# A change to a kernel

A Trainium2 kernel in raw Bass. Each change is traced through the code before it is run; then its result is given, and at the end why.

## The inputs

From the reference program:

~~~python
kernel_name = 'mk_gnn_preln_d2_gnn_r64_707eb5'
~~~

The reference program's inputs, by name, type and shape:

~~~text
x: float32 [100000, 32]
src: int32 [50000]
dst: int32 [50000]
edge_attr_2: float32 [50000, 2]
L0_gnn_weight: float32 [9, 32, 32]
L0_gnn_root_w: float32 [32, 32]
L0_gnn_root_b: float32 [32]
L1_gnn_W_gat: float32 [32, 256]
L1_gnn_att_src: float32 [8, 32]
L1_gnn_att_dst: float32 [8, 32]
L1_gnn_bias_gat: float32 [32]
L1_gnn_w1: float32 [32, 128]
L1_gnn_b1: float32 [128]
L1_gnn_w2: float32 [128, 32]
L1_gnn_b2: float32 [32]
L1_gnn_g1: float32 [32]
L1_gnn_be1: float32 [32]
L1_gnn_g2: float32 [32]
L1_gnn_be2: float32 [32]
~~~

## The kernel

This version passes the check below. Parts that the changes do not touch are left out, as marked.

~~~python
import concourse.bass as bass
from concourse import mybir
from concourse.alu_op_type import AluOpType as ALU
from contextlib import ExitStack
F32 = mybir.dt.float32
I32 = mybir.dt.int32
ACT = mybir.ActivationFunctionType
AX = mybir.AxisListType
N, E, F, H, HID, KS = 100000, 50000, 32, 8, 128, 9
P = 125
TN = N // P
NB, NJ, CE = 5, 5, 16
SE = NJ * CE
TE = NB * SE
NC = NB * NJ
CN = TN // NC
W = CE * F
G = CE // 4
GF = 4 * F
WT = G * P
EPS = 1e-5
SLOPE = 0.2
DMAS = 16 * CE
N_BOOT = 6 * 4 + 2 + 2 + 2 + 4
HALVES = 2 * NJ
UNIT_AT = (0, 1, 3, 4, 6, 7, 9)
UNIT_AT_D = (0, 1, 2)
NU, ND = len(UNIT_AT), len(UNIT_AT_D)
SLOTS = NU + ND
assert NB * SLOTS * CE == TN and SLOTS == 2 * NJ
CREDIT = 4
class Uses:
    def __init__(self, depth=1):
        self.depth, self.base, self.n = depth, 0, 0
    def next(self):
        self.at = self.base + self.n
        self.room = self.at + CREDIT - min(self.n, self.depth - 1)
        bank = self.n % self.depth
        self.n += 1
        return self.at, bank
    def loop(self, b, per):
        self.first = self.base + self.n
        self.base, self.n = self.first + b * per, 0
    def end(self, times, per):
        assert self.n == per, (self.n, per)
        self.base, self.n = self.first + times * per, 0
    def restart(self):
        self.base, self.n = self.base + self.n, 0
DIFF_T = (0, 3, 0, 3, 0)
NORMED = (2, 0)
HE = (0, 3, 4, 0, 3)
B_USES = dict(t=3 * NU + 5 * NJ, c=3 * NU + 4 * NJ, f=4 * NU, n=3 * NU + 2 * NJ)
D_USES = dict(t=2 * NJ + 3 * ND, c=2 * NJ + 3 * ND, f=4 * ND, n=NJ + 3 * ND)
def node_stages(starts, waves, w):
    at = {}
    for stage, lag in (("n3", 2), ("n2", 1), ("n1", 0)):
        for u, start in enumerate(starts):
            if (start + lag) % waves == w:
                at[stage] = (u, start + lag >= waves)
    return at
def turn(h, first=False, last=False):
    at = node_stages(UNIT_AT, HALVES, h)
    for stage, lag in ((("e3", 1), ("e1", 0)) if h % 2 == 0 else (("e4", 1), ("e2", 0))):
        at[stage] = ((h // 2 - lag) % NJ, h // 2 < lag)
    return {stage: (n, back) for stage, (n, back) in at.items() if not (first and back or last and not back)}
def gnn_program(nc, x, src, dst, edge_attr, w0, root_w, root_b, w_gat, att_src, att_dst, bias_gat,
                w1, b1, w2, b2, g1, be1, g2, be2, out):
    x1_table = nc.dram_tensor("x1_table", [N, F], F32, kind="Internal").ap()
    x1_plain = nc.dram_tensor("x1_plain", [P, TN * F], F32, kind="Internal").ap()
    x1_dst = nc.dram_tensor("x1_dst", [NC, P, W], F32, kind="Internal").ap()
    base_dst = nc.dram_tensor("base_dst", [NC, P, W], F32, kind="Internal").ap()
    x_rows = x.rearrange("(p t) f -> p (t f)", p=P)
    x1_rows = x1_table[0:N, :].rearrange("(p t) f -> p (t f)", p=P)
    out_rows = out.rearrange("(p t) f -> p (t f)", p=P)
    edge_slots = lambda a: a.rearrange("(b p s) -> p b s", b=NB, p=P)
    with ExitStack() as ctx:
        sb = lambda name, shape, dt=F32: ctx.enter_context(nc.sbuf_tensor(name, shape, dt))
        ps = lambda name: ctx.enter_context(nc.psum_tensor(name, [128, 512], F32))
        sem = lambda name: ctx.enter_context(nc.semaphore(name))
        region1 = sb("region1", [128, TE * F])
        region2 = sb("region2", [128, TE * F])
        msgs = diff = region1
        beta = region2[:, 0:H * TE]
        self_logit = region2[:, H * TE:2 * H * TE]
        denom = region2[:, 2 * H * TE:3 * H * TE]
        masked = region2[:, 3 * H * TE:4 * H * TE]
        weighted = region2[:, 3 * H * TE:3 * H * TE + 2048]
        flat2 = lambda at, n: region2[:, 2 * H * TE + at * W:2 * H * TE + (at + n) * W].rearrange("p (k w) -> p k w", w=W)
        rows_out, base_out, spare = flat2(0, NJ), flat2(NJ, 2), flat2(NJ + 2, 3)
        basis = region2[:, 0:TE * KS]
        products = region2[:, TE * KS:TE * KS + 2 * KS * GF]
        w0_bd = region2[:, 5904:5904 + KS * GF]
        attr = region1[:, 0:800]
        hats = region1[:, 800:3200]
# ... lines 95 to 97 left out
        row_i = region1[0:1, 6500:6500 + 2 * NB * P].bitcast(I32)
        dst_i = region1[:, 7800:7800 + TE].bitcast(I32)
        dst_f = region1[:, 8200:8200 + TE]
        att = region1[:, 8600:8600 + 2 * H * F].rearrange("p (k c) -> p k c", k=2)
        gat = region1[:, 9200:9200 + H * F]
        ring = sb("ring", [128, NJ, W])
        index = sb("index", [128, NJ, CE], I32)
        index_out = sb("index_out", [128, NJ, CE], I32)
        nodes = sb("nodes", [128, NJ, 2 * W])
        xT = sb("xT", [128, 3, WT]); hT = sb("hT", [128, 5, WT])
        sq = sb("sq", [128, 4, W]); hrow = sb("hrow", [128, 4, W])
        var = sb("var", [128, 5, CE]); std = sb("std", [128, 5, CE]); rstd = sb("rstd", [128, 5, CE])
        hid = sb("hid", [128, 4, WT])
        stage = sb("stage", [128, W])
        ident = sb("ident", [128, 128]); ident_bias = sb("ident_bias", [128, 128]); center = sb("center", [128, GF])
        root_bd = sb("root_bd", [128, GF])
        gat_bd = sb("gat_bd", [128, H * GF])
        base_bd = sb("base_bd", [128, GF])
        att_vec = sb("att_vec", [128, 2 * H])
        att_bd = sb("att_bd", [128, 4, 2 * H]); src_bd = sb("src_bd", [128, 4, H])
# ... lines 118 to 121 left out
        g2_b = sb("g2_b", [128, F]); be2_b = sb("be2_b", [128, F])
        cont = sb("cont", [128, TE]); cont_next = sb("cont_next", [128, TE])
        head = sb("head", [128, TE]); tail = sb("tail", [128, TE])
        degree = sb("degree", [128, TE])
        scatter_to = sb("scatter_to", [128, TE], I32)
        row_cont = sb("row_cont", [33, NB * P]); row_pass = sb("row_pass", [33, NB * P])
        row_pass_back = sb("row_pass_back", [33, NB * P])
        tails = sb("tails", [128, 2 * NB * (F + 1)]); tails_row = sb("tails_row", [33, 1 + P])
        carry_in = sb("carry_in", [33, P]); carry_row = sb("carry_row", [128, P]); carry_last = sb("carry_last", [33, 1])
        carry = sb("carry", [128, 2 * NB * (F + 1)])
        next_i = sb("next_i", [128, NB], I32)
        a_ends, a_in = region2[0:F + 1, 0:1 + 2 * NB * P], region2[0:F + 1, 1280:1280 + NB * P]
        a_carry = region2[0:F + 1, 1920:1920 + NB * P], region2[0:F + 1, 2560:2560 + NB * P]
        flat = nodes[0:H, :, :].rearrange("p j w -> p (j w)")
        s_ends, s_in, s_carry = flat[:, 0:1 + 2 * NB * P], (flat[:, 1280:1280 + NB * P], flat[:, 1920:1920 + NB * P]), \
            (flat[:, 2560:2560 + NB * P], flat[:, 3200:3200 + NB * P])
        T = [ps(f"T{i}") for i in range(2)]
        C = [ps(f"C{i}") for i in range(2)]
        V = [ps(f"V{i}") for i in range(4)]
        VE = [V[0], V[1], C[1], T[1]]
        edges_in = sem("edges_in"); ends_in = sem("ends_in")
        boot_dma = sem("boot_dma"); boot_pool = sem("boot_pool"); boot_dve = sem("boot_dve")
        boot_pe = sem("boot_pe"); boot_act = sem("boot_act")
        ring_dma = [sem(f"ring_dma{j}") for j in range(NJ)]
        index_in = [sem(f"index_in{j}") for j in range(NJ)]
        ring_used = sem("ring_used")
        ring_filled = sem("ring_filled")
        nodes_in = [sem(f"nodes_in{j}") for j in range(NJ)]
        nodes_ready = sem("nodes_ready")
        base_ready = sem("base_ready")
        rows_used = sem("rows_used")
        nodes_out = [sem(f"nodes_out{j}") for j in range(NJ)]
        unit_in = [sem(f"unit_in{k}") for k in range(SLOTS)]
        unit_out = [sem(f"unit_out{k}") for k in range(SLOTS)]
        unit_done = sem("unit_done")
        x1_ready = sem("x1_ready")
# ... lines 158 to 177 left out
        normed = lambda k: unit(hrow, k) if k < 4 else unit(spare, 1)
        summed = unit(spare, 2)
        place = lambda k: nodes[0:P, k // 2, k % 2 * W:(k % 2 + 1) * W]
        BOOT = 0
        @block.sync
        def _(sp):
            n = [0]
            def load(to, frm, done=None, **kw):
                sp.dma_start(to, frm, **kw).then_inc(done or boot_dma, 16)
                n[0] += done is None
            def index_load(of, b, j, done):
                if done is not None:
                    sp.wait_ge(ring_dma[j], done)
                rows = of.rearrange("(b p j s) -> b p j s", b=NB, p=P, j=NJ)
                sp.dma_start(index[0:P, j, :], rows[b, :, j, :] if isinstance(b, int) else rows[bass.ds(b, 1), :, j, :]).then_inc(index_in[j], 16)
            for j in range(NJ):
                index_load(src, 0, j, None)
            load(dst_i[0:P, :].rearrange("p (b s) -> p b s", b=NB), edge_slots(dst), edges_in)
            load(attr[0:P, :].rearrange("p (b s) -> p b s", b=NB), edge_attr.rearrange("(b p s) a -> p b (s a)", b=NB, p=P), edges_in)
            for j in range(NJ):
                sp.dma_start(nodes[0:P, j, :], x_rows[:, j * 2 * W:(j + 1) * 2 * W]).then_inc(nodes_in[j], 16)
            sp.wait_ge(boot_dve, 1)
            ends = dst.rearrange("(c s) -> s c", s=SE)
            load(row_i[0:1, 0:NB * P], ends[0:1, :], ends_in, allow_slow_non_contiguous=True)
            load(row_i[0:1, NB * P:2 * NB * P], ends[SE - 1:SE, :], ends_in, allow_slow_non_contiguous=True)
            first = ends[0, :].rearrange("(b p) -> p b", b=NB)
            load(next_i[0:P - 1, :], first[1:P, :], ends_in, allow_slow_non_contiguous=True)
            load(next_i[P - 1:P, 0:NB - 1], first[0:1, 1:NB], ends_in, allow_slow_non_contiguous=True)
            sp.wait_ge(boot_pool, 3)
            for t in range(4):
                q = slice(t * F, (t + 1) * F)
                load(w0_bd[q, :].rearrange("f (k t o) -> f k t o", k=KS, t=4)[:, :, t, :], w0.rearrange("k f o -> f k o"))
                load(root_bd[q, q], root_w)
                load(gat[q, :], w_gat)
                load(w1_q[q, t, :], w1)
                load(cols[q, 1:2], g1.rearrange("(f a) -> f a", a=1))
                load(cols[q, 2:3], be1.rearrange("(f a) -> f a", a=1))
            load(cols[:, 0:1], b1.rearrange("(f a) -> f a", a=1))
            load(w2_c[:, :], w2)
            for k, v in enumerate((att_src, att_dst)):
                load(att[:, k, :], v.rearrange("(a h) f -> a (h f)", a=1).to_broadcast([128, H * F]))
            for k, v in enumerate((g2, be2)):
                load((g2_b, be2_b)[k][0:P, :], v.rearrange("(a f) -> a f", a=1).to_broadcast([P, F]))
            for k, v in enumerate((bias_gat, b2)):
                load(bias_row[0:1, k, 0:F], v.rearrange("(a f) -> a f", a=1))
            load(nodes[P:P + 1, :, :].rearrange("a j (s f) -> a (j s) f", f=F),
                 root_b.rearrange("(a b f) -> a b f", a=1, b=1).to_broadcast([1, NJ * 2 * CE, F]))
            load(ring[P:P + 1, :, :].rearrange("a j (s f) -> a (j s) f", f=F),
                 root_b.rearrange("(a b f) -> a b f", a=1, b=1).to_broadcast([1, NJ * CE, F]))
            assert n[0] == N_BOOT, n[0]
            def a_chunk(b, j, more):
                c = b * NJ + j
                index_load(src if more else dst, b + 1 if more else 0, j, (b + 1) * DMAS)
                sp.wait_ge(nodes_ready, c + 1)
                for to in (x1_rows, x1_plain):
                    sp.dma_start(to[:, bass.ds(c * 2 * W, 2 * W)], nodes[0:P, j, :]).then_inc(nodes_out[j], 16)
                if more:
                    sp.wait_ge(nodes_out[j], (b + 1) * 32)
                    sp.dma_start(nodes[0:P, j, :], x_rows[:, bass.ds((c + NJ) * 2 * W, 2 * W)]).then_inc(nodes_in[j], 16)
            sp.wait_ge(boot_dve, 2)
            with sp.Fori(0, NB - 1) as b:
                for j in range(NJ):
                    a_chunk(b, j, True)
            for j in range(NJ):
                a_chunk(NB - 1, j, False)
            def unit_load(u, k):
                sp.dma_start(place(k), x1_plain[:, bass.ds(u * W, W)]).then_inc(unit_in[k], 16)
            def unit_store(u, k, count):
                sp.wait_ge(unit_done, count)
                sp.dma_start(out_rows[:, bass.ds(u * W, W)], place(k)).then_inc(unit_out[k], 16)
# ... lines 248 to 253 left out
            def b_turn(b, h, at, more):
# ... lines 255 to 264 left out
                if "e2" in at:
                    j = at["e2"][0]
                    sp.wait_ge(x1_ready, b * NJ + j + 1)
                    sp.dma_start(x1_dst[bass.ds(b * NJ + j, 1), :, :].rearrange("a p w -> (a p) w"), unit(rows_out, j)).then_inc(x1_saved[j], 16)
                if "e4" in at:
                    j, back = at["e4"]
# ... lines 271 to 278 left out
            for h in range(HALVES):
                b_turn(NB - 1, h, turn(h), False)
            for h in range(2):
                b_turn(NB, h, turn(h, last=True), False)
            def d_turn(b, w, more):
                if more:
                    index_load(src, b + 1, w, (2 * NB + b + 1) * DMAS)
                at = node_stages(UNIT_AT_D, NJ, w)
                if "n3" in at:
                    u, k = at["n3"][0], NU + at["n3"][0]
                    unit_store(NB * NU + b * ND + u, k, NB * NU + b * ND + u + 1)
                    if more:
                        sp.wait_ge(unit_out[k], (b + 1) * 16)
                        unit_load(NB * NU + (b + 1) * ND + u, k)
# ... lines 293 to 295 left out
            for w in range(NJ):
                d_turn(NB - 1, w, False)
            def e_load(c, j):
                sp.dma_start(nodes[0:P, j, 0:W], x1_dst[bass.ds(c, 1), :, :].rearrange("a p w -> (a p) w")).then_inc(nodes_in[j], 16)
                sp.dma_start(nodes[0:P, j, W:2 * W], base_dst[bass.ds(c, 1), :, :].rearrange("a p w -> (a p) w")).then_inc(nodes_in[j], 16)
# ... lines 301 to 313 left out
            for j in range(NJ):
                sp.wait_ge(ring_dma[j], 4 * NB * DMAS)
        @block.gpsimd
        def _(pool):
            pool.memset(ident[:, :], 0.0).then_inc(boot_pe, 1)
            pool.memset(w0_bd[:, :], 0.0).then_inc(boot_pool, 1)
            pool.memset(root_bd[:, :], 0.0).then_inc(boot_pool, 1)
            pool.memset(w1_q[:, :, :], 0.0).then_inc(boot_pool, 1)
            pool.wait_ge(boot_pe, 1)
            pool.affine_select(out=ident[:, :], in_=ident[:, :], compare_op=ALU.not_equal, fill=1.0, base=0,
                               pattern=[[-1, 128]], channel_multiplier=1).then_inc(boot_pool, 1)
            pool.wait_ge(boot_pool, 4)
            pool.affine_select(out=ident_bias[:, :], in_=ident[:, :], compare_op=ALU.is_gt, fill=1.0, base=P,
                               pattern=[[0, 128]], channel_multiplier=-1).then_inc(boot_pool, 1)
            pool.iota(scatter_to[:, :], pattern=[[P * SE, NB], [1, SE]], base=N, channel_multiplier=SE).then_inc(boot_pool, 1)
            last_row = pool.to_reg(N - 1)
            def gather(table, j):
                pool.sem_inc(cleared, 1)
                for s in range(CE):
                    pool.indirect_dma_start(
                        out=ring[0:P, j, s * F:(s + 1) * F], out_offset=None, in_=table,
                        in_offset=bass.IndirectOffsetOnAxis(ap=index[0:P, j, s:s + 1], axis=0)).then_inc(ring_dma[j], 16)
            def gather_phase(table, phase, used):
                with pool.Fori(0, NB) as b:
                    for j in range(NJ):
                        pool.wait_ge(index_in[j], 16 * NB * phase + 16 * (b + 1))
                        pool.wait_ge(ring_used, NC * used + b * NJ + j + 1)
                        gather(table, j)
            gather_phase(x[:, :], 0, 0)
            def gather_dst(b, j):
                pool.wait_ge(index_in[j], 16 * NB + 16 * (b + 1))
                pool.wait_ge(ring_used, NC + b * NJ + j + 1)
                gather(x[:, :], j)
            def scatter_x1(c, j):
                pool.wait_ge(x1_ready, c + 1)
                pool.sem_inc(cleared, 1)
                for s in range(CE):
                    pool.indirect_dma_start(
                        out=x1_table[:, :], out_offset=bass.IndirectOffsetOnAxis(ap=index_out[0:P, j, s:s + 1], axis=0),
                        in_=rows_out[0:P, j, s * F:(s + 1) * F], in_offset=None,
                        bounds_check=last_row, oob_is_err=False).then_inc(rows_landed[j], 16)
            for j in range(NJ):
                gather_dst(0, j)
            for j in range(NJ):
                pool.wait_ge(nodes_out[j], NB * 32)
            with pool.Fori(0, NB - 1) as b:
                for j in range(NJ):
                    scatter_x1(b * NJ + j, j)
                    gather_dst(b + 1, j)
            for j in range(NJ):
                scatter_x1((NB - 1) * NJ + j, j)
            for j in range(NJ):
                pool.wait_ge(rows_landed[j], NB * DMAS)
            gather_phase(x1_table[0:N, :], 2, 2)
            for k in range(SLOTS):
                pool.wait_ge(unit_out[k], 16 * NB)
            with pool.Fori(0, NB) as b:
                for j in range(NJ):
                    pool.wait_ge(ring_filled, b * NJ + j + 1)
                    pool.sem_inc(cleared, 1)
                    for s in range(CE):
                        pool.indirect_dma_start(
                            out=out[:, :], out_offset=bass.IndirectOffsetOnAxis(ap=index_out[0:P, j, s:s + 1], axis=0),
                            in_=ring[0:P, j, s * F:(s + 1) * F], in_offset=None,
                            bounds_check=last_row, oob_is_err=False).then_inc(ring_dma[j], 16)
        @block.tensor
        def _(pe):
            tq, cq, vq, fq = Uses(2), Uses(2), Uses(4), Uses(4)
            mm = nc.tensor.matmul
            pe.sem_inc(ring_used, NJ)
            def transpose(rows, then=None):
                at, bank = tq.next()
                pe.wait_ge(t_done, tq.room)
                for g in range(G):
                    i = nc.tensor.transpose(T[bank][:, g * P:(g + 1) * P], rows[:, g * GF:(g + 1) * GF], ident[0:P, 0:P])
                    i.then_inc(t_ready, 1) if g == G - 1 else None
                return at
            def product(cols_T, right, n=GF, bias=None, plus=None, t_at=None, frees=None):
                at, bank = cq.next()
                pe.wait_ge(c_done, cq.room)
# ... lines 394 to 408 left out
            for m in range(2):
                for q, (lo, hi) in enumerate(((0, 4 * P), (4 * P, NB * P))):
                    to = V[1][0:33, m * 128:m * 128 + P] if q else V[2 * m][0:33, 0:4 * P]
                    mm(to, ones[0:1, 0:33], row_s[0:1, m * NB * P + lo:m * NB * P + hi],
                       start=True, stop=True).then_inc(boot_pe, 1)
            pe.wait_ge(boot_dma, 16 * N_BOOT)
            nc.tensor.transpose(V[3][:, 256:256 + GF], root_bd[:, :], ident[:, :]).then_inc(boot_pe, 1)
            pe.wait_ge(t_done, CREDIT)
            def hidden(nT, quarters=range(4)):
                for t in quarters:
                    at, bank = fq.next()
                    pe.wait_ge(f_done, fq.room)
                    mm(V[4 - fq.depth + bank][:, 0:WT], w1_q[:, t, :], nT, start=True, stop=True).then_inc(f_ready, 1)
            def back_product(nT):
                at, bank = cq.next()
                pe.wait_ge(c_done, cq.room)
                mm(C[bank][0:P, :], ones[:, 0:P], bias_row[:, 1, :], start=True, stop=True, skip_group_check=True)
                for g in range(G):
                    mm(C[bank][0:P, g * GF:(g + 1) * GF], nT[:, g * P:(g + 1) * P], center[:, :], start=False, stop=True, skip_group_check=True)
                for t in range(4):
                    pe.wait_ge(f_done, fq.at - 3 + t + 1 + CREDIT)
                    for g in range(G):
                        i = mm(C[bank][0:P, (4 * g + t) * F:(4 * g + t + 1) * F], hid[:, t, g * P:(g + 1) * P], w2_c[:, :],
                               start=False, stop=True, skip_group_check=True)
                i.then_inc(c_ready, 1)
            def to_T(cols_T, right, t_at, bias=None, plus=None):
                at, bank = tq.next()
                pe.wait_ge(t_done, tq.room)
                pe.wait_ge(t_done, t_at + 1 + CREDIT)
                if plus is not None:
                    mm(T[bank][0:P, :], ident_bias[0:P + 1, 0:P], plus, start=True, stop=True, skip_group_check=True)
                else:
                    mm(T[bank][0:P, :], ones[:, 0:P], bias_row[:, bias, :], start=True, stop=True, skip_group_check=True)
                for g in range(G):
                    i = mm(T[bank][0:P, g * GF:(g + 1) * GF], cols_T[:, g * P:(g + 1) * P], right, start=False, stop=True, skip_group_check=True)
                i.then_inc(t_ready, 1)
            def values(j, g, pieces):
                for q in pieces:
                    at, bank = vq.next()
                    pe.wait_ge(v_done, vq.room)
                    mm(V[bank][0:P, 0:3 * GF], hT[:, HE[j], g * P:(g + 1) * P], w0_bd[:, q * 3 * GF:(q + 1) * 3 * GF],
                       start=True, stop=True).then_inc(v_ready, 1)
            st_t, st = {}, {}
            def a_wave(jx, jh, jv, b):
                h, old = {}, st_t.get("h0")
                def rows_T(k):
                    if jh is not None:
                        pe.wait_ge(c_done, st[k] + 1 + CREDIT)
                        h[k] = transpose(unit(hrow, k))
                def center_rows(k):
                    if jx is not None:
                        if k == 0:
                            pe.wait_ge(ring_dma[jx], (b + 1) * DMAS)
                        if k == 1:
                            pe.wait_ge(nodes_in[jx], (b + 1) * 16)
                        t = transpose(unit(ring, jx) if k == 0 else nodes[0:P, jx, (k - 1) * W:k * W])
                        return t
                def centred(k, t):
                    if jx is not None:
                        st[k] = product(xT[:, k, :], center[:, :], t_at=t, frees=ring_used if k == 0 else None)
                def dense(k):
                    if jh is not None:
                        to_T(hT[:, k, :], root_bd[:, :], h[k], plus=nodes[0:P + 1, jh, (k - 1) * W:k * W])
                def weigh(g, *pieces):
                    if jv is not None:
                        if g == 0 and pieces[0] == 0:
                            pe.wait_ge(t_done, old + 1 + CREDIT)
                        values(jv, g, pieces)
# ... lines 477 to 492 left out
                if jh is not None:
                    st_t["h0"] = h[0]
            def a_block(b, first, last=False):
                for w in range(2 if last else NJ):
                    if first and w == 1:
                        pe.wait_ge(boot_dve, 4)
                    a_wave(None if last else w, None if first and w == 0 or last and w == 1 else (w - 1) % NJ,
                           None if first and w < 2 else (w - 2) % NJ, b)
# ... lines 501 to 526 left out
            def b_turn(b, at):
# ... lines 528 to 546 left out
                if "e1" in at:
                    j = at["e1"][0]
                    pe.wait_ge(ring_dma[j], (NB + b + 1) * DMAS)
                    t["e1"] = transpose(unit(ring, j))
                if "e2" in at:
# ... lines 552 to 584 left out
            for h in range(2):
                b_turn(NB, turn(h, last=True))
            def d_turn(b, w, first=False, last=False):
                at = {} if last else node_stages(UNIT_AT_D, NJ, w)
                t = {}
# ... lines 590 to 603 left out
                if not last:
                    pe.wait_ge(ring_dma[w], (2 * NB + b + 1) * DMAS)
                    t["d1"] = transpose(unit(ring, w))
                if not first:
# ... lines 608 to 650 left out
            def x_rows(j, c):
                pe.wait_ge(stage_ready, c + 1)
                st["x"] = transpose(stage[0:P, :])
            def x_values(j, g):
                if g == 0:
                    pe.wait_ge(t_done, st["x"] + 1 + CREDIT)
                for q in range(2):
                    at, bank = vq.next()
                    pe.wait_ge(v_done, vq.room)
                    mm(VE[bank][0:P, :], hT[:, DIFF_T[j], g * P:(g + 1) * P], gat_bd[:, q * 512:(q + 1) * 512],
                       start=True, stop=True).then_inc(v_ready, 1)
# ... lines 662 to 705 left out
        def _(act):
# ... lines 707 to 710 left out
            def evac(to, rows=128, width=WT, func=ACT.Copy, **kw):
                at, bank = tq.next()
                act.wait_ge(t_ready, at + 1)
                nc.scalar.activation(to, T[bank][0:rows, 0:width], func, **kw).then_inc(t_done, 1)
            def square(k, rows=None):
                if rows is None:
                    at, bank = cq.next()
                    act.wait_ge(c_ready, at + 1)
                    rows = C[bank][0:P, :]
                nc.scalar.activation(squares(k), rows, ACT.Square).then_inc(sq_ready, 1)
            def root(k):
                at, _ = nq.next()
                act.wait_ge(var_ready, at + 1)
                nc.scalar.activation(unit(std, k), unit(var, k), ACT.Sqrt, scale=1.0 / F, bias=cols[0:P, 3:4]).then_inc(std_ready, 1)
            def hidden(quarters=range(4)):
                for t in quarters:
                    at, bank = fq.next()
                    act.wait_ge(f_ready, at + 1)
                    nc.scalar.activation(hid[:, t, :], V[4 - fq.depth + bank][:, 0:WT], ACT.Relu, bias=cols[:, 0:1]).then_inc(f_done, 1)
            def affine():
                evac(xT[:, 2, :], func=ACT.Identity, scale=cols[:, 1:2], bias=cols[:, 2:3])
            def a_wave(jx, jh):
                x, h = jx is not None, jh is not None
                if h: evac(hT[:, HE[jh], :]); evac(hT[:, 1, :]); root(2)
                if x: evac(xT[:, 0, :]); square(0)
                if h: evac(nodes[0:P, jh, 0:W], rows=P, width=W); evac(hT[:, 2, :])
                if x: root(0); evac(xT[:, 1, :]); square(1)
                if h:
                    evac(nodes[0:P, jh, W:2 * W], rows=P, width=W)
                    act.wait_ge(t_done, tq.at + 1 + CREDIT)
                    act.sem_inc(nodes_ready, 1)
                if x: root(1); evac(xT[:, 2, :]); square(2)
            def a_block(first, last=False):
                for w in range(2 if last else NJ):
                    a_wave(None if last else w, None if first and w == 0 or last and w == 1 else (w - 1) % NJ)
# ... lines 746 to 794 left out
            for h in range(2):
                b_turn(NB, turn(h, last=True))
            def d_turn(w, first=False, last=False):
                at = {} if last else node_stages(UNIT_AT_D, NJ, w)
                if "n3" in at: affine()
# ... lines 800 to 823 left out
            for m in range(2):
                if m == 1:
                    for k in range(2):
                        half = beta[0:P, k * H * TE // 2:(k + 1) * H * TE // 2]
                        act.wait_ge(exp_in, k + 1)
                        nc.scalar.activation(half, half, ACT.Exp).then_inc(exp_ready, 1)
# ... lines 830 to 835 left out
            def x_stage(c):
                nc.scalar.activation(stage[0:P, :], diff[0:P, bass.ds(c * W, W)], ACT.Copy).then_inc(stage_ready, 1)
# ... lines 838 to 864 left out
                e_block(b + 1, b)
                tq.end(NB - 1, 2 * NJ + 2); cq.end(NB - 1, NJ); fq.end(NB - 1, 4 * NJ); nq.end(NB - 1, 2 * NJ)
            e_block(None, NB - 1)
        @block.vector
        def _(dve):
            v = nc.vector
            steps = Uses()
            R = NB * P
            tq, cq, vq, nq, rq = Uses(2), Uses(2), Uses(4), Uses(), Uses(2)
            slots = lambda a: a.rearrange("p (s f) -> p s f", f=F)
            wide = lambda a: a.unsqueeze(2).to_broadcast([P, CE, F])
            def step(i):
                at, _ = steps.next()
                i.then_inc(dve_step, 1)
                dve.wait_ge(dve_step, at + 1)
            dve.sem_inc(c_done, CREDIT)
            dve.sem_inc(v_done, CREDIT)
            dve.sem_inc(msgs_done, CREDIT)
            v.memset(cols[:, 3:4], EPS)
            v.memset(bias_row[:, :, :], 0.0)
            v.memset(next_i[:, :], -1).then_inc(boot_dve, 1)
            for a, value in ((ones, 1.0), (gat_bd, 0.0), (center, 0.0), (att_bd, 0.0), (src_bd, 0.0),
                             (cont, 0.0), (cont_next, 0.0), (row_cont, 0.0), (row_pass, 0.0),
                             (row_pass_back, 0.0), (tails_row, 0.0), (carry_last, 0.0), (tails, 0.0), (carry_row, 0.0)):
                i = v.memset(a[:, :] if len(a.shape) == 2 else a[:, :, :], value)
            step(i)
            for t in range(4):
                q = slice(t * F, (t + 1) * F)
                i = v.memset(center[q, q], 1.0 / F)
            step(i)
            dve.wait_ge(boot_pool, 6)
# ... lines 896 to 900 left out
            hat = hats[0:P, :].rearrange("p (k t a) -> p a k t", a=2, k=3)
            of = lambda k: hats[0:P, k * 2 * TE:(k + 1) * 2 * TE]
            step(v.tensor_scalar(u, u, 1.0, 0.0, ALU.min, ALU.max))
            v.tensor_scalar(of(0), u, -2.0, 1.0, ALU.mult, ALU.add)
# ... lines 905 to 909 left out
            step(v.tensor_scalar(of(1), of(1), -2.0, 1.0, ALU.mult, ALU.add))
            for k in range(KS):
                i = v.tensor_tensor(basis[0:P, :].rearrange("p (g k t) -> p g k t", k=KS, t=4)[:, :, k, :],
                                    hat[:, 0, k // 3, :].rearrange("p (g t) -> p g t", t=4),
                                    hat[:, 1, k % 3, :].rearrange("p (g t) -> p g t", t=4), ALU.mult)
# ... lines 915 to 920 left out
            v.tensor_tensor(blocks(cont_next)[:, :, 0:SE - 1], *same, ALU.is_equal)
            v.tensor_tensor(blocks(head), d, d[:, :, 0:1].to_broadcast([P, NB, SE]), ALU.is_equal)
            v.tensor_tensor(blocks(tail), d, d[:, :, SE - 1:SE].to_broadcast([P, NB, SE]), ALU.is_equal)
            nxt, on, past = hrow[0:P, 0, 0:NB], hrow[0:P, 1, 0:TE], hrow[0:P, 2, 0:TE]
            v.tensor_copy(nxt, next_i[0:P, :])
            step(v.tensor_copy(past, scatter_to[0:P, :]))
# ... lines 927 to 940 left out
            v.tensor_tensor(row_pass_back[:, 0:R - 1], row_cont[:, 1:R], whole[:, 1:R], ALU.mult)
            dve.wait_ge(boot_dma, 16 * N_BOOT)
            dve.wait_ge(boot_pe, 6)
            step(v.tensor_copy(root_bd[:, :], V[3][:, 256:256 + GF]))
            dve.sem_inc(boot_dve, 2)
            def spread(k):
                at, _ = nq.next()
                dve.wait_ge(sq_ready, at + 1)
                v.tensor_reduce(unit(var, k), slots(squares(k)), AX.X, ALU.add).then_inc(var_ready, 1)
                return at
            def scale_of(k, at):
                dve.wait_ge(std_ready, at + 1)
                step(v.reciprocal(unit(rstd, k), unit(std, k)))
            def bank_ready():
                at, bank = cq.next()
                dve.wait_ge(c_ready, at + 1)
                return at, C[bank][0:P, :]
            def relu_rows(k, at):
                _, rows = bank_ready()
                scale_of(k, at)
                v.scalar_tensor_tensor(out=slots(normed(k)), in0=slots(rows), scalar=0.0, in1=wide(unit(rstd, k)),
                                       op0=ALU.max, op1=ALU.mult).then_inc(c_done, 1)
            def rows_over_std(k, at):
                at_c, rows = bank_ready()
                scale_of(k, at)
                v.tensor_tensor(slots(unit(hrow, k)), slots(rows), wide(unit(rstd, k)), ALU.mult).then_inc(c_done, 1)
                return at_c
            def scan_block(rows, b):
                here = bass.ds(b * SE, SE)
                feature = rows[0:P, :].rearrange("p (t f) -> p t f", f=F)
                dve.wait_ge(msgs_done, rq.at + 1 + CREDIT)
                for f in range(F):
                    i = v.tensor_tensor_scan(feature[:, here, f], cont[0:P, here], feature[:, here, f], 0.0, ALU.mult, ALU.add)
                step(i)
                return feature
            def total_block(b):
                here = slice(b * SE, (b + 1) * SE)
                feature = msgs[0:P, :].rearrange("p (t f) -> p t f", f=F)[:, here, :]
                on = cont_next[0:P, here]
                step(v.scalar_tensor_tensor(out=feature, in0=on.unsqueeze(2).to_broadcast([P, SE, F]), scalar=-1.0, in1=feature,
                                            op0=ALU.add, op1=ALU.mult))
                for f in range(F):
                    i = v.tensor_tensor_scan(feature[:, ::-1, f], on[:, ::-1], feature[:, ::-1, f], 0.0, ALU.mult, ALU.add)
                step(i)
# ... lines 985 to 1017 left out
            def a_wave(x, cv):
                pending = []
                def products_of(g):
                    rq.next()
                    dve.wait_ge(msgs_done, rq.room)
                    for q in range(3):
                        at, bank = vq.next()
                        dve.wait_ge(v_ready, at + 1)
                        to = (g % 2) * KS * GF + q * 3 * GF
                        v.tensor_tensor(products[0:P, to:to + 3 * GF].rearrange("p (k o) -> p k o", o=F),
                                        V[bank][0:P, 0:3 * GF].rearrange("p (k o) -> p k o", o=F),
                                        basis[0:P, bass.ds((cv * G + g) * 4 * KS + q * 12, 12)].unsqueeze(2).to_broadcast([P, 12, F]),
                                        ALU.mult).then_inc(v_done, 1)
                    pending.append((g, at))
                def sum_of():
                    g, at = pending.pop(0)
                    dve.wait_ge(v_done, at + 1 + CREDIT)
                    v.tensor_reduce(msgs[0:P, bass.ds(cv * W + g * GF, GF)],
                                    products[0:P, (g % 2) * KS * GF:(g % 2 + 1) * KS * GF].rearrange("p (k c) -> p c k", k=KS),
                                    AX.X, ALU.add).then_inc(msgs_done, 1)
# ... lines 1038 to 1048 left out
                if back: sum_of()
            def a_block(b, first, last=False):
                for w in range(2 if last else NJ):
                    a_wave(not last, None if first and w < 2 else b * NJ + w - 2)
                    if first and w == 0:
                        make_weights()
                    if w == 1 and not first:
                        scan_block(msgs, b - 1)
                    if (w == 3 or last and w == 1) and not first:
                        total_block(b - 1)
# ... lines 1059 to 1094 left out
            def finish_rows(x1_part, to, at, signal):
                at_c = rows_over_std(3, at)
                v.tensor_tensor(slots(x1_part), slots(x1_part), be2_b[0:P, :].unsqueeze(1).to_broadcast([P, CE, F]), ALU.add)
                dve.wait_ge(c_done, at_c + 1 + CREDIT)
                step(v.tensor_tensor(slots(unit(hrow, 3)), slots(unit(hrow, 3)), g2_b[0:P, :].unsqueeze(1).to_broadcast([P, CE, F]), ALU.mult))
                v.tensor_tensor(to, x1_part, unit(hrow, 3), ALU.add).then_inc(signal, 1)
            heads_of = lambda a: a[0:P, :].rearrange("p (h t) -> p h t", h=H)
            def logits_dst(c):
                now = bass.ds(c * CE, CE)
                _, rows = bank_ready()
                logits = rows[:, 0:2 * H * CE].rearrange("p (s h) -> p h s", h=2 * H)
                step(v.tensor_copy(heads_of(beta)[:, :, now], logits[:, H:2 * H, :]))
                own = heads_of(self_logit)[:, :, now]
                v.tensor_tensor(own, logits[:, 0:H, :], heads_of(beta)[:, :, now], ALU.add).then_inc(c_done, 1)
                dve.wait_ge(c_done, cq.at + 1 + CREDIT)
                step(v.scalar_tensor_tensor(out=own, in0=own, scalar=SLOPE, in1=own, op0=ALU.mult, op1=ALU.max))
            def logits_src(c):
                now = bass.ds(c * CE, CE)
                v.tensor_tensor(diff[0:P, bass.ds(c * W, W)], unit(hrow, 0), diff[0:P, bass.ds(c * W, W)], ALU.subtract)
                _, rows = bank_ready()
                bt = heads_of(beta)[:, :, now]
                v.tensor_tensor(bt, rows[:, 0:H * CE].rearrange("p (s h) -> p h s", h=H), bt, ALU.add).then_inc(c_done, 1)
                dve.wait_ge(c_done, cq.at + 1 + CREDIT)
                step(v.scalar_tensor_tensor(out=bt, in0=bt, scalar=SLOPE, in1=bt, op0=ALU.mult, op1=ALU.max))
                step(v.tensor_tensor(bt, bt, heads_of(self_logit)[:, :, now], ALU.subtract))
            st = {}
            def aggregate(b, c):
                here, rows = bass.ds(c * CE, CE), msgs[0:P, bass.ds(c * W, W)]
                for d, ends in enumerate((head, tail)):
                    step(v.tensor_tensor(slots(summed), carry[0:P, bass.ds((d * NB + b) * (F + 1), F)].unsqueeze(1).to_broadcast([P, CE, F]),
                                         wide(ends[0:P, here]), ALU.mult))
                    step(v.tensor_tensor(rows, rows, summed, ALU.add))
                step(v.tensor_tensor(slots(rows), slots(rows), wide(degree[0:P, here]), ALU.mult))
            def b_turn(b, at):
# ... lines 1129 to 1147 left out
                if "e2" in at:
# ... lines 1149 to 1152 left out
                    _, rows = bank_ready()
                    v.tensor_tensor(unit(rows_out, j), rows, msgs[0:P, bass.ds(c * W, W)], ALU.add).then_inc(c_done, 1)
                    v.tensor_copy(index_out[0:P, j, :], scatter_to[0:P, bass.ds(c * CE, CE)]).then_inc(x1_ready, 1)
                if "n1" in at: relu_rows(1, spread(1))
            cq.restart()
# ... lines 1158 to 1161 left out
            STEPS = 4 * NU + NJ * (1 + 5 + 1 + 2)
# ... lines 1163 to 1167 left out
            for h in range(2):
                b_turn(NB, turn(h, last=True))
            def d_turn(b, w, first=False, last=False):
                at = {} if last else node_stages(UNIT_AT_D, NJ, w)
                norm = {}
# ... lines 1173 to 1197 left out
            with dve.Fori(0, NB - 1) as b:
                D_STEPS = 3 * NJ + 1 + 4 * ND
# ... lines 1200 to 1208 left out
            def to_segments(a):
                for h in range(H):
                    own = heads_of(a)[:, h, ::-1]
                    i = v.tensor_tensor_scan(own, cont_next[0:P, ::-1], own, 0.0, ALU.mult, ALU.max)
                step(i)
# ... lines 1214 to 1261 left out
            def x_products(c, g, pending):
                rq.next()
                dve.wait_ge(msgs_done, rq.room)
                for q in range(2):
                    at, bank = vq.next()
                    dve.wait_ge(v_ready, at + 1)
                    to = (g % 2) * H * GF + q * 512
                    v.tensor_tensor(weighted[0:P, to:to + 512].rearrange("p (h t o) -> p h t o", h=4, t=4),
                                    VE[bank][0:P, :].rearrange("p (h t o) -> p h t o", h=4, t=4),
                                    heads_of(beta)[:, 4 * q:4 * q + 4, bass.ds(c * CE + 4 * g, 4)].unsqueeze(3).to_broadcast([P, 4, 4, F]),
                                    ALU.mult).then_inc(v_done, 1)
                pending.append((g, at))
            def x_sum(c, pending):
                g, at = pending.pop(0)
                dve.wait_ge(v_done, at + 1 + CREDIT)
                v.tensor_reduce(diff[0:P, bass.ds(c * W + g * GF, GF)],
                                weighted[0:P, (g % 2) * H * GF:(g % 2 + 1) * H * GF].rearrange("p (h c) -> p c h", h=H),
                                AX.X, ALU.add).then_inc(msgs_done, 1)
            def e_block(x_block, y_block):
                x, y = x_block is not None, y_block is not None
                pending, spreads = [], {}
                def y_sum(j):
                    c = y_block * NJ + j
                    if j > 0:
                        dve.wait_ge(row_ready, y_block * NJ + j)
                    step(v.tensor_tensor(slots(unit(hrow, 1)), carry[0:P, 0:F].unsqueeze(1).to_broadcast([P, CE, F]),
                                         wide(head[0:P, bass.ds(c * CE, CE)]), ALU.mult))
                    step(v.tensor_tensor(unit(hrow, 1), unit(hrow, 1), diff[0:P, bass.ds(c * W, W)], ALU.add))
                    dve.wait_ge(nodes_in[j], NB * 16 + (y_block + 1) * 32)
                    v.tensor_tensor(unit(hrow, 1), unit(hrow, 1), nodes[0:P, j, W:2 * W], ALU.add).then_inc(sum_ready, 1)
                def y_norm(j):
                    scale_of(2, spreads["sum"])
                    v.tensor_tensor(slots(unit(hrow, NORMED[j % 2])), slots(unit(hrow, 1)), wide(unit(rstd, 2)), ALU.mult).then_inc(row_ready, 1)
                def y_finish(j):
                    dve.wait_ge(ring_dma[j], (3 * NB + y_block) * DMAS)
                    c = y_block * NJ + j
                    v.tensor_copy(index_out[0:P, j, :], scatter_to[0:P, bass.ds(c * CE, CE)])
                    finish_rows(nodes[0:P, j, 0:W], ring[0:P, j, :], spreads["ff"], ring_filled)
                    dve.wait_ge(ring_filled, c + 1)
                    dve.sem_inc(rows_used, 1)
# ... lines 1302 to 1337 left out
            with dve.Fori(0, NB - 1) as b:
                STEPS = 3 + 5 * NJ
# ... lines 1340 to 1344 left out
_INS = ["x", "src", "dst", "edge_attr_2", "L0_gnn_weight", "L0_gnn_root_w", "L0_gnn_root_b", "L1_gnn_W_gat",
        "L1_gnn_att_src", "L1_gnn_att_dst", "L1_gnn_bias_gat", "L1_gnn_w1", "L1_gnn_b1", "L1_gnn_w2", "L1_gnn_b2",
        "L1_gnn_g1", "L1_gnn_be1", "L1_gnn_g2", "L1_gnn_be2"]
def kernel(**inputs):
# ... lines 1349 to 1353 left out
    for name in _INS:
        a = np.ascontiguousarray(inputs[name])
        arrays[f"in_{name}"] = a
        args.append(nc.dram_tensor(f"in_{name}", a.shape, mybir.dt.from_np(a.dtype), kind="ExternalInput").ap())
    out = nc.dram_tensor("out_rows", (N, F), F32, kind="ExternalOutput").ap()
# ... lines 1359 to 1362 left out
~~~

## The check

Each version is built for the chip and then run in the instruction-level simulator with its race detector on. The run must end, and the outputs must be finite and agree with the reference within bounds. A version can fail by a data race, a semaphore race, a deadlock, NaN or inf, wrong values, a read of memory that it has not written, or a refusal by the build. The simulator fills memory that was never written with NaN and refuses most reads of bytes that still belong to an earlier tile.

## Change 1, to the kernel above

~~~diff
--- before.py
+++ after.py
@@ -21,7 +21,7 @@
 EPS = 1e-5
 SLOPE = 0.2
 DMAS = 16 * CE
-N_BOOT = 6 * 4 + 2 + 2 + 2 + 4
+N_BOOT = 6 * 4 + 2 + 2 + 2 + 3
 HALVES = 2 * NJ
 UNIT_AT = (0, 1, 3, 4, 6, 7, 9)
 UNIT_AT_D = (0, 1, 2)
@@ -29,6 +29,7 @@
 SLOTS = NU + ND
 assert NB * SLOTS * CE == TN and SLOTS == 2 * NJ
 CREDIT = 4
+ROWS = 128
 class Uses:
     def __init__(self, depth=1):
         self.depth, self.base, self.n = depth, 0, 0
@@ -139,6 +140,7 @@
         C = [ps(f"C{i}") for i in range(2)]
         V = [ps(f"V{i}") for i in range(4)]
         VE = [V[0], V[1], C[1], T[1]]
+        index_set = sem("index_set"); root_b_in = sem("root_b_in")
         edges_in = sem("edges_in"); ends_in = sem("ends_in")
         boot_dma = sem("boot_dma"); boot_pool = sem("boot_pool"); boot_dve = sem("boot_dve")
         boot_pe = sem("boot_pe"); boot_act = sem("boot_act")
@@ -190,6 +192,9 @@
                     sp.wait_ge(ring_dma[j], done)
                 rows = of.rearrange("(b p j s) -> b p j s", b=NB, p=P, j=NJ)
                 sp.dma_start(index[0:P, j, :], rows[b, :, j, :] if isinstance(b, int) else rows[bass.ds(b, 1), :, j, :]).then_inc(index_in[j], 16)
+            sp.dma_start(ring[P:P + 1, :, :].rearrange("a j (s f) -> a (j s) f", f=F),
+                         root_b.rearrange("(a b f) -> a b f", a=1, b=1).to_broadcast([1, NJ * CE, F])).then_inc(root_b_in, 16)
+            sp.wait_ge(index_set, 2)
             for j in range(NJ):
                 index_load(src, 0, j, None)
             load(dst_i[0:P, :].rearrange("p (b s) -> p b s", b=NB), edge_slots(dst), edges_in)
@@ -222,8 +227,6 @@
                 load(bias_row[0:1, k, 0:F], v.rearrange("(a f) -> a f", a=1))
             load(nodes[P:P + 1, :, :].rearrange("a j (s f) -> a (j s) f", f=F),
                  root_b.rearrange("(a b f) -> a b f", a=1, b=1).to_broadcast([1, NJ * 2 * CE, F]))
-            load(ring[P:P + 1, :, :].rearrange("a j (s f) -> a (j s) f", f=F),
-                 root_b.rearrange("(a b f) -> a b f", a=1, b=1).to_broadcast([1, NJ * CE, F]))
             assert n[0] == N_BOOT, n[0]
             def a_chunk(b, j, more):
                 c = b * NJ + j
@@ -331,14 +334,16 @@
                 pool.sem_inc(cleared, 1)
                 for s in range(CE):
                     pool.indirect_dma_start(
-                        out=ring[0:P, j, s * F:(s + 1) * F], out_offset=None, in_=table,
-                        in_offset=bass.IndirectOffsetOnAxis(ap=index[0:P, j, s:s + 1], axis=0)).then_inc(ring_dma[j], 16)
+                        out=ring[0:ROWS, j, s * F:(s + 1) * F], out_offset=None, in_=table,
+                        in_offset=bass.IndirectOffsetOnAxis(ap=index[0:ROWS, j, s:s + 1], axis=0),
+                        bounds_check=last_row, oob_is_err=False).then_inc(ring_dma[j], 16)
             def gather_phase(table, phase, used):
                 with pool.Fori(0, NB) as b:
                     for j in range(NJ):
                         pool.wait_ge(index_in[j], 16 * NB * phase + 16 * (b + 1))
                         pool.wait_ge(ring_used, NC * used + b * NJ + j + 1)
                         gather(table, j)
+            pool.wait_ge(root_b_in, 16)
             gather_phase(x[:, :], 0, 0)
             def gather_dst(b, j):
                 pool.wait_ge(index_in[j], 16 * NB + 16 * (b + 1))
@@ -349,13 +354,14 @@
                 pool.sem_inc(cleared, 1)
                 for s in range(CE):
                     pool.indirect_dma_start(
-                        out=x1_table[:, :], out_offset=bass.IndirectOffsetOnAxis(ap=index_out[0:P, j, s:s + 1], axis=0),
-                        in_=rows_out[0:P, j, s * F:(s + 1) * F], in_offset=None,
+                        out=x1_table[:, :], out_offset=bass.IndirectOffsetOnAxis(ap=index_out[0:ROWS, j, s:s + 1], axis=0),
+                        in_=rows_out[0:ROWS, j, s * F:(s + 1) * F], in_offset=None,
                         bounds_check=last_row, oob_is_err=False).then_inc(rows_landed[j], 16)
             for j in range(NJ):
                 gather_dst(0, j)
             for j in range(NJ):
                 pool.wait_ge(nodes_out[j], NB * 32)
+            pool.wait_ge(index_set, 2)
             with pool.Fori(0, NB - 1) as b:
                 for j in range(NJ):
                     scatter_x1(b * NJ + j, j)
@@ -373,8 +379,8 @@
                     pool.sem_inc(cleared, 1)
                     for s in range(CE):
                         pool.indirect_dma_start(
-                            out=out[:, :], out_offset=bass.IndirectOffsetOnAxis(ap=index_out[0:P, j, s:s + 1], axis=0),
-                            in_=ring[0:P, j, s * F:(s + 1) * F], in_offset=None,
+                            out=out[:, :], out_offset=bass.IndirectOffsetOnAxis(ap=index_out[0:ROWS, j, s:s + 1], axis=0),
+                            in_=ring[0:ROWS, j, s * F:(s + 1) * F], in_offset=None,
                             bounds_check=last_row, oob_is_err=False).then_inc(ring_dma[j], 16)
         @block.tensor
         def _(pe):
@@ -877,6 +883,8 @@
                 at, _ = steps.next()
                 i.then_inc(dve_step, 1)
                 dve.wait_ge(dve_step, at + 1)
+            v.memset(index[96:128, :, :], N).then_inc(index_set, 1)
+            v.memset(index_out[96:128, :, :], N).then_inc(index_set, 1)
             dve.sem_inc(c_done, CREDIT)
             dve.sem_inc(v_done, CREDIT)
             dve.sem_inc(msgs_done, CREDIT)
~~~

### Trace

1. The hunks, in order.
- `N_BOOT` goes from 34 to 33: the SP assert and the PE and DVE waits on `boot_dma`.
- `ROWS = 128` is added, against `P = 125`.
- New semaphores `index_set` and `root_b_in`.
- SP: the `root_b` load into `ring[125]` moves to the top and increments `root_b_in`; `sp.wait_ge(index_set, 2)` precedes the first `index_load`.
- SP: the old `ring[P:P + 1]` load on `boot_dma` is removed.
- Pool `gather`: `ring` and `index` widen to `0:128`, with `bounds_check=last_row, oob_is_err=False`; `pool.wait_ge(root_b_in, 16)` precedes phase 0.
- Pool `scatter_x1`: `index_out` and `rows_out` widen to `0:128`; `pool.wait_ge(index_set, 2)` precedes the loop.
- Pool final scatter: `index_out` and `ring` widen to `0:128`.
- DVE: two memsets of `N` into `index[96:128]` and `index_out[96:128]`, each adding 1 to `index_set`.

2. Does the boot count agree? Loads without `done`: 6 × 4 = 24, `cols` and `w2_c` 26, `att` 28, `g2_b`/`be2_b` 30, `bias_row` 32, `nodes[P]` 33. The assert holds and both waits become 528. The moved DMA bypasses `load`, so it is not counted.

3. Can the new waits hang? The DVE memsets are the first DVE instructions and wait on nothing, so `index_set` reaches 2. SP issues the `root_b` DMA before its own wait, so `root_b_in` reaches 16. Each wait needs every increment of its semaphore, so no other set of increments can meet it. `ring_dma` and `rows_landed` still gain 16 per DMA, `DMAS` = 256 per chunk: after trip b = 0 of phase 0 `ring_dma[j]` is 256, after b = 4 it is 1280, and at the end 4 × 5 × 256 = 5120. The Trainium skill, "DMA: Bandwidth & Descriptors", states that a GpSimd DMA posts all 16 increments whatever its shape.

4. Are the memsets ordered against their neighbours? `index[96:125]` overlaps `sp.dma_start(index[0:P, j, :], ...)`; `sp.wait_ge(index_set, 2)` closes that. Pool reads `index[125:128]` after `pool.wait_ge(index_in[j], 16)`, which follows that SP wait. `index_out[96:125]` is rewritten on DVE by `v.tensor_copy(index_out[0:P, j, :], ...)`; `step(i)` waits on a later DVE instruction in between. Pool has its own `index_set` wait before the first scatter. The value 100000 is below 2^24, exact in fp32, and partition 96 starts a quadrant. Rows 125 to 127 keep 100000 throughout, above `last_row` = 99999.

5. Is `ring[125]` still ordered for PE? The removed load was covered by `pe.wait_ge(boot_dma, 16 * N_BOOT)`. Now PE passes `pe.wait_ge(ring_dma[jx], (b + 1) * DMAS)` in `center_rows(0)`, those gathers follow `pool.wait_ge(root_b_in, 16)`, and so the bias row has landed before any PE read. The line that reads `ring[0:P + 1]` is left out (`b_turn`, `product`). The gather now names `ring[125:128]` as destination. The passing scatters already use `oob_is_err=False` with `scatter_to` based at `N` into an `[N, F]` table, so out-of-range rows are skipped there. Whether a skipped gather row leaves its SBUF destination untouched, the Trainium skill does not say. Ordering of the wider write against PE rests on `pool.wait_ge(ring_used, ...)`, which already guards the same column slot `j`.

6. What lies under `rows_out[125:128]`? `flat2(0, NJ)` starts at column `2 * H * TE` = 2 × 8 × 400 = 6400 and spans 5 × 512, so columns 6400 to 8960 of `region2`. The printed writer is `v.tensor_tensor(unit(rows_out, j), rows, msgs[0:P, ...], ALU.add)`, whose inputs have 125 partitions. Other tenants of those columns:
- `products`, columns 3600 to 5904: outside, and written on `0:P`.
- `w0_bd`, columns 5904 to 7056: `pool.memset(w0_bd[:, :], 0.0)` covers all 128 partitions.
- `a_ends`, `a_in`, `a_carry`: partitions 0 to 32, columns below 3200.
- `denom`, 6400 to 9600: used in a later phase, on `0:P`.

So partitions 125 to 127 are written only up to column 7056.

7. The scatter by hand. `scatter_x1(0, 0)` reads columns 6400 to 6912: rows 125 to 127 hold `w0_bd` data from boot, written under another view of the same tensor `region2`, and ordered through `x1_ready`. `scatter_x1(1, 1)` reads 6912 to 7424. Slot s covers 6912 + 32s to 6944 + 32s; s = 3 ends at 7040; s = 4 covers 7040 to 7072 and crosses 7056. From j = 1, s = 4 onward, through j = 4 on every trip to c = 24, the source pattern names bytes in partitions 125 to 127 that no printed line writes. The diff adds no memset for them.

8. The final scatter has the same shape. `in_=ring[0:ROWS, ...]`: row 125 holds `root_b`, rows 0 to 124 come from `finish_rows`, and rows 126 and 127 have no writer if the gathers skip them. It comes later than step 7.

9. Does naming unwritten bytes amount to a failure? The check states that never-written memory is filled with NaN, and refusal is stated for bytes of an earlier tile. `region2` and `ring` are single raw tensors held for the whole kernel, so no earlier tile owns these bytes. The NaN rows pair with index 100000, which the bounds check drops, so none reaches `x1_table` or `out`. The open point is whether the source of a scatter is taken whole before the bounds test; the check lists a read of unwritten memory as a failure, and the direct source side of the DMA is the fixed pattern `rows_out[0:ROWS, j, ...]`, not selected by the index. In the passing version every skipped row had a written source, so this case is new.

10. Is there a race on the widened source? Rows 125 to 127 of columns 6400 to 7056 are otherwise only read by PE in `values` (`w0_bd`), read against read. The bias row `ring[125]` is read by the final scatter long after `root_b_in`. Repeated index 100000 in three rows targets nothing. `dve.wait_ge(ring_dma[j], (3 * NB + y_block) * DMAS)` still orders `ring` reuse in the last phase.

11. Weighing. Counts, waits and memset ordering close in steps 2 to 5 and 10. The one access with no closing writer is the scatter source: `rows_out[0:ROWS]` at j = 1, s = 4 names partitions 125 to 127 beyond column 7056, on every schedule, and before the matching read of `ring[126:128]`. The bounds check protects the destination but no line writes those source bytes. A gather that disturbed `ring[125]` would give wrong values only at the final comparison, later still. The forecast is a read of never-written memory in `scatter_x1`; a pass remains possible if dropped rows are not read.

Verdict before the run: it reads memory that it has not written, or goes out of bounds (chance of passing: 40 in 100).

### Result

The version read memory that it had not written, or went out of bounds.

~~~text
RuntimeError: Attempt to read data for sbuf tensor region2 (id: 7) accessed memory that's partially uninitialized
~~~

## Trying a fix

Step 7 found this: the message's `region2` holds `rows_out`, whose partitions 125 to 127 have no writer beyond column 7056. Step 8's `ring[126:128]` is the same slip. Early memsets must supply both, the `ring` one before `root_b` lands; columns below 7056 belong to Pool's `w0_bd` memset.

~~~diff
--- before.py
+++ after.py
@@ -193,7 +193,7 @@
                 rows = of.rearrange("(b p j s) -> b p j s", b=NB, p=P, j=NJ)
                 sp.dma_start(index[0:P, j, :], rows[b, :, j, :] if isinstance(b, int) else rows[bass.ds(b, 1), :, j, :]).then_inc(index_in[j], 16)
+            sp.wait_ge(index_set, 4)
             sp.dma_start(ring[P:P + 1, :, :].rearrange("a j (s f) -> a (j s) f", f=F),
                          root_b.rearrange("(a b f) -> a b f", a=1, b=1).to_broadcast([1, NJ * CE, F])).then_inc(root_b_in, 16)
-            sp.wait_ge(index_set, 2)
             for j in range(NJ):
                 index_load(src, 0, j, None)
@@ -362,5 +362,5 @@
             for j in range(NJ):
                 pool.wait_ge(nodes_out[j], NB * 32)
-            pool.wait_ge(index_set, 2)
+            pool.wait_ge(index_set, 4)
             with pool.Fori(0, NB - 1) as b:
                 for j in range(NJ):
@@ -886,4 +886,6 @@
             v.memset(index[96:128, :, :], N).then_inc(index_set, 1)
             v.memset(index_out[96:128, :, :], N).then_inc(index_set, 1)
+            v.memset(ring[96:128, :, :], 0.0).then_inc(index_set, 1)
+            v.memset(region2[96:128, 5904 + KS * GF:2 * H * TE + NJ * W], 0.0).then_inc(index_set, 1)
             dve.sem_inc(c_done, CREDIT)
             dve.sem_inc(v_done, CREDIT)
~~~

Columns 7056 to 8960 and all of `ring[96:128]` are now written before any scatter. Four memsets make the count 4 in both waits, and SP waits before the `root_b` load, so zeros cannot overwrite it. No new storage is needed. Risks are a left-out tenant of those `region2` columns during boot, and a skipped gather row that disturbs `ring[125]`. Neither is likely, so a pass is favoured. Chance of passing: 80 in 100.

The patched version passed the check.

The patched version passed, which confirms the missing writer in `region2`. "Early memsets must supply both" says more than the runs show: the `ring` memset was not tested alone. The patch only quiets the check, since the bounds check drops the rows before and after it. The `root_b` load gives up its start ahead of the DVE memsets. Left-out boot lines were guessed not to use the filled columns. A chip was not run.

## Why change 1 failed

The deciding rule comes from the message: the simulator refuses an indirect scatter whose SBUF source pattern includes unwritten bytes, even where index `N` exceeds `last_row` and the bounds check drops the row. Before the change the scatters read `0:P` only, which kept them off partitions 125 to 127.

By the code only the checker objects to this read: the bytes lie inside `region2`, and the original scatters rely on the same `bounds_check=last_row, oob_is_err=False`.

The trace in hindsight. Steps 6 and 7 decided it: the patched version fills the span that they worked out by hand. The message settles the doubt of steps 9 and 11: the simulator refuses the unwritten source bytes despite the bounds check. The pass of the patched version suggests that skipped gather rows leave `ring[125]` intact in the simulator (step 5), which settles nothing for the chip. The failing run stopped before the read of step 8, and no run shows whether that read fails without the `ring` memset. Step 6 inferred the `0:P` extent of `unit(rows_out, j)` and `denom`, whose lines are left out. Step 5 rested on the unseen PE reader of `ring[125]`.

To carry over. When an indirect scatter's SBUF source is widened to padding partitions whose indices are out of range, list column by column who writes those partitions before the first scatter. The simulator refuses the unwritten bytes even though the bounds check would drop the rows.
